# A change to a kernel

A Trainium2 kernel in Tile for eight cores. Each change is traced through the code before it is run; then its result is given, and at the end why.

## The inputs

From the reference program:

~~~python
kernel_name = 'mk_prb_d1_jaxref_r8_ec47f4'
_drawn_inputs = setup_float32
def setup_float32(seed: int=0):
    np.random.seed(seed)
    _w = jnp.asarray
    def _L0_attn_setup():
        import jax, jax.numpy as jnp
        import numpy as np
        import math
        N_HEADS = 16
        def _rope_cache(seq_len, head_dim, dtype):
            half = head_dim // 2
            inv_freq = 1.0 / 10000.0 ** (jnp.arange(half, dtype=jnp.float32) / half)
            t = jnp.arange(seq_len, dtype=jnp.float32)
            freqs = jnp.einsum('t,f->tf', t, inv_freq)
            cos = jnp.repeat(jnp.cos(freqs), 2, axis=-1).astype(dtype)
            sin = jnp.repeat(jnp.sin(freqs), 2, axis=-1).astype(dtype)
            return (cos, sin)
        def _rotate_half(x):
            x1 = x[..., ::2]
            x2 = x[..., 1::2]
            return jnp.stack((-x2, x1), axis=-1).reshape(x.shape)
        key = jax.random.key(0)
        ks = jax.random.split(key, 5)
        B, T, D = (2, 256, 256)
        s = 1.0 / math.sqrt(D)
        return {'x': jax.random.normal(ks[0], (B, T, D), dtype=jnp.float32), 'Wq': jax.random.normal(ks[1], (D, D), dtype=jnp.float32) * s, 'Wk': jax.random.normal(ks[2], (D, D), dtype=jnp.float32) * s, 'Wv': jax.random.normal(ks[3], (D, D), dtype=jnp.float32) * s, 'Wo': jax.random.normal(ks[4], (D, D), dtype=jnp.float32) * s}
    _L0_attn_in = _L0_attn_setup()
    def _L0_ffn_setup():
        import jax, jax.numpy as jnp
        import numpy as np
        BF16 = jnp.bfloat16
        E4M3 = jnp.float8_e4m3fn
        FEATURES = 256
        HIDDEN = 1024
        B, S = (4, 256)
        def _qdot(x, w, out_dtype=BF16):
            return jnp.dot(x.astype(E4M3), w.astype(E4M3), preferred_element_type=out_dtype)
        key = jax.random.key(0)
        k1, k2, k3 = jax.random.split(key, 3)
        x = jax.random.normal(k1, (B, S, FEATURES), dtype=BF16)
        w_gating = jax.random.normal(k2, (2, FEATURES, HIDDEN), dtype=jnp.float32) / np.sqrt(FEATURES)
        w_linear = jax.random.normal(k3, (HIDDEN, FEATURES), dtype=jnp.float32) / np.sqrt(HIDDEN)
        return {'x': x, 'w_gating': w_gating, 'w_linear': w_linear}
    _L0_ffn_in = _L0_ffn_setup()
    _d = {'L0_attn_x': _L0_attn_in['x'], 'L0_attn_Wq': _L0_attn_in['Wq'], 'L0_attn_Wk': _L0_attn_in['Wk'], 'L0_attn_Wv': _L0_attn_in['Wv'], 'L0_attn_Wo': _L0_attn_in['Wo'], 'L0_ffn_w_gating': _L0_ffn_in['w_gating'], 'L0_ffn_w_linear': _L0_ffn_in['w_linear']}
    _x0 = _d['L0_attn_x']
    _d['L0_attn_x'] = jax.random.normal(jax.random.fold_in(jax.random.key(0), 1), (4, 512, 256), dtype=_x0.dtype)
    del _x0
    return _d
def setup_float32(seed=0):
    import zlib
    import numpy as np
    out = dict(_drawn_inputs(seed))
    spreads = {}
    factors = {}
    for name, (base, spread) in spreads.items():
        noise = np.random.default_rng([zlib.crc32(name.encode()), seed]).standard_normal(out[name].shape)
        drawn = base * np.exp(spread * noise) if base else spread * noise
        out[name] = jnp.asarray(drawn.astype(out[name].dtype))
    for name, factor in factors.items():
        out[name] = (out[name] * factor).astype(out[name].dtype)
    return out
def setup_inputs():
    return {k: jnp.asarray(v).astype(jnp.bfloat16) for k, v in setup_float32(0).items()}
~~~

## The kernel

This version passes the check below.

~~~python
import numpy as np
from concourse import mybir
from concourse.libnrt import CoreAddress, get_dma_mask_from_physical
from concourse.replica_groups import logical_to_physical_core_id
BF = mybir.dt.bfloat16
F16 = mybir.dt.float16
F32 = mybir.dt.float32
U16 = mybir.dt.uint16
ALU = mybir.AluOpType
ACT = mybir.ActivationFunctionType
MAGIC = 1.5 * 2.0 ** 30
EPS = 1e-5
SQ = 2.0 ** -8
def input_shard_spec():
    return {
        "L0_attn_x": (("core_a", "core_b"), None, None),
        "L0_attn_Wq": ("hbm", None),
        "L0_attn_Wk": ("hbm", None),
        "L0_attn_Wv": ("hbm", None),
        "L0_attn_Wo": (None, "hbm"),
        "L0_ffn_w_gating": (None, None, "hbm"),
        "L0_ffn_w_linear": ("hbm", None),
    }
def route(arm, rank):
    tgt = logical_to_physical_core_id(arm.logical - arm.logical % 8 + rank, arm.node_id_4)
    pc = CoreAddress.from_physical(tgt)
    return dict(pid=pc.pnc, routing_id=pc.rid, dma_engine_mask=get_dma_mask_from_physical(int(arm) % 128, tgt))
def consts():
    perm = np.zeros((128, 256), np.float32)
    for h in range(8):
        for j in range(16):
            perm[16 * h + j, 32 * h + j] = 1.0
        for i in range(8):
            perm[16 * h + 2 * i + 1, 32 * h + 16 + 2 * i] = -1.0
            perm[16 * h + 2 * i, 32 * h + 16 + 2 * i + 1] = 1.0
    ident = np.eye(128, dtype=np.float32)
    fold = np.zeros((128, 128), np.float32)
    for a in range(4):
        for s in range(32):
            for r in range(32):
                if s % 16 == r % 16:
                    fold[32 * a + s, 32 * a + r] = 1.0
    inv = 1.0 / 10000.0 ** (np.arange(8, dtype=np.float32) / 8)
    fr = np.arange(512, dtype=np.float32)[None, :] * inv[:, None]
    cos = np.repeat(np.cos(fr), 2, axis=0)
    sin = np.repeat(np.sin(fr), 2, axis=0)
    table = np.tile(np.concatenate([cos, sin], axis=0), (4, 1))
    return np.concatenate([ident, perm, fold, table], axis=1).astype(np.float16)
def kernel(tc, ins, outs):
    nc = tc.nc
    x, out = ins["L0_attn_x"], outs[0]
    wq, wk, wv, wo = (ins["L0_attn_" + n] for n in ("Wq", "Wk", "Wv", "Wo"))
    wg, wl = ins["L0_ffn_w_gating"], ins["L0_ffn_w_linear"]
    cdram = nc.inline_tensor(consts())
    with tc.sbuf_pool(name="sbuf", bufs=1) as sb, tc.psum_pool(name="ps", bufs=1) as ps:
        big = lambda n: ps.tile([128, 2, 512], F32, name=n, tag="big", bufs=3)
        acc = lambda n: ps.tile([128, 512], F32, name=n, tag="acc", bufs=2)
        xt = [sb.tile([128, 256], BF, name=f"x{t}") for t in range(4)]
        cst = sb.tile([128, 1024], F16, name="cst")
        wk_s, wq_s, wv_s = (sb.tile([128, 256], BF, name=n) for n in ("wk_s", "wq_s", "wv_s"))
        wo_s = sb.tile([128, 2, 128], BF, name="wo_s")
        wg_s = sb.tile([128, 2, 2, 512], BF, name="wg_s")
        wl_s = sb.tile([128, 4, 256], BF, name="wl_s")
        for t in range(4):
            nc.sync.dma_start(out=xt[t][:], in_=x[0, t * 128:(t + 1) * 128, :])
        nc.scalar.dma_start(out=cst[:, 0:512], in_=cdram[:, 0:512])
        nc.scalar.dma_start(out=wk_s[:], in_=wk[:, :])
        nc.scalar.dma_start(out=wq_s[:], in_=wq[:, :])
        nc.sync.dma_start(out=cst[:, 512:1024], in_=cdram[:, 512:1024])
        nc.sync.dma_start(out=wv_s[:], in_=wv[:, :])
        nc.sync.dma_start(out=wg_s[:, 0], in_=wg[0].rearrange("(c p) n -> p c n", p=128))
        nc.sync.dma_start(out=wg_s[:, 1], in_=wg[1].rearrange("(c p) n -> p c n", p=128))
        nc.sync.dma_start(out=wl_s[:], in_=wl[:, :].rearrange("(c p) d -> p c d", p=128))
        nc.sync.dma_start(out=wo_s[:], in_=wo[:, :].rearrange("(c p) k -> p c k", p=128))
        ident, perm, fold, table = cst[:, 0:128], cst[:, 128:384], cst[:, 384:512], cst[:, 512:1024]
        epst = sb.tile([128, 1], F32, name="epst")
        nc.gpsimd.memset(epst[:], EPS)
        ones = sb.tile([128, 32], BF, name="ones")
        nc.gpsimd.memset(ones[:], 1.0)
        vp = sb.tile([128, 4, 8, 32], BF, name="vp")
        nc.gpsimd.memset(vp[:, :, :, 16:32], 0.0)
        wop = sb.tile([128, 2, 8, 32], BF, name="wop")
        nc.gpsimd.memset(wop[:, :, :, 16:32], 0.0)
        st = sb.tile([128, 4, 6], F32, name="st")
        mv = sb.tile([128, 4, 2], F32, name="mv")
        lnv = sb.tile([128, 4], F32, name="lnv")
        rstd = sb.tile([128, 4], F32, name="rstd")
        xnT = sb.tile([128, 2, 512], F16, name="xnT")
        xqT = sb.tile([128, 2, 512], F16, name="xqT")
        xn = [sb.tile([128, 256], F16, name=f"xn{t}") for t in range(4)]
        for t2 in range(2):
            for t in (2 * t2, 2 * t2 + 1):
                nc.vector.bn_stats(out=st[:, t, :], in_=xt[t][:])
                nc.vector.bn_aggr(out=mv[:, t, :], in_=st[:, t, :])
            s2 = slice(2 * t2, 2 * t2 + 2)
            nc.scalar.activation(out=lnv[:, s2], in_=mv[:, s2, 1], func=ACT.Ln, bias=epst[:], scale=1.0)
            nc.scalar.activation(out=rstd[:, s2], in_=lnv[:, s2], func=ACT.Exp, scale=-0.5)
            for t in (2 * t2, 2 * t2 + 1):
                nc.vector.tensor_scalar(out=xn[t][:], in0=xt[t][:], scalar1=mv[:, t, 0:1], scalar2=rstd[:, t:t + 1],
                                        op0=ALU.subtract, op1=ALU.mult)
                tp = ps.tile([128, 2, 128], F16, name="tp", tag="acc", bufs=2)
                for c in range(2):
                    nc.tensor.transpose(tp[:, c, :], xn[t][:, c * 128:(c + 1) * 128], ident)
                nc.scalar.copy(out=xnT[:, :, t * 128:(t + 1) * 128], in_=tp[:])
        for t2 in range(2):
            s = slice(256 * t2, 256 * t2 + 256)
            nc.vector.tensor_scalar(out=xqT[:, :, s], in0=xnT[:, :, s], scalar1=SQ, scalar2=None, op0=ALU.mult)
            nc.vector.tensor_scalar(out=xqT[:, :, s].bitcast(U16), in0=xqT[:, :, s].bitcast(U16), scalar1=MAGIC, scalar2=MAGIC,
                                    op0=ALU.add, op1=ALU.subtract)
        wT = {}
        for n, w_s in (("k", wk_s), ("q", wq_s)):
            p = acc("w" + n)
            for c in range(2):
                nc.tensor.matmul(p[:, c * 256:(c + 1) * 256], w_s[:, c * 128:(c + 1) * 128], perm, start=True, stop=True)
            wT[n] = sb.tile([128, 512], BF, name="wT" + n)
            nc.vector.tensor_copy(out=wT[n][:], in_=p[:])
        p = acc("wvp")
        for c in range(2):
            nc.tensor.matmul(p[:, c * 128:(c + 1) * 128], wv_s[:, c * 128:(c + 1) * 128], ident, start=True, stop=True)
        wvT = sb.tile([128, 256], BF, name="wvT")
        nc.vector.tensor_copy(out=wvT[:], in_=p[:, 0:256])
        kp = sb.tile([128, 2, 512], BF, name="kp")
        kf = sb.tile([128, 2, 512], BF, name="kf")
        qp = sb.tile([128, 2, 512], BF, name="qp")
        def proj(n, dst):
            p = big("pr" + n)
            for g in range(2):
                for c in range(2):
                    nc.tensor.matmul(p[:, g, :], wT[n][:, c * 256 + g * 128:c * 256 + (g + 1) * 128], xnT[:, c, :], start=c == 0, stop=c == 1)
                nc.vector.tensor_tensor(out=dst[:, g, :], in0=p[:, g, :], in1=table, op=ALU.mult)
        proj("k", kp)
        p = big("fk")
        for g in range(2):
            nc.tensor.matmul(p[:, g, :], fold, kp[:, g, :], start=True, stop=True)
            nc.scalar.copy(out=kf[:, g, :], in_=p[:, g, :])
        proj("q", qp)
        p = acc("pv")
        for kb in range(4):
            for c in range(2):
                nc.tensor.matmul(p[:, kb * 128:(kb + 1) * 128], xnT[:, c, kb * 128:(kb + 1) * 128], wvT[:, c * 128:(c + 1) * 128], start=c == 0, stop=c == 1)
        nc.vector.tensor_copy(out=vp[:, :, :, 0:16], in_=p[:].rearrange("p (k h d) -> p k h d", k=4, h=8))
        wgq = sb.tile([128, 2, 2, 512], F16, name="wgq")
        wlq = sb.tile([128, 4, 256], F16, name="wlq")
        for u in range(2):
            nc.gpsimd.tensor_scalar(out=wgq[:, u], in0=wg_s[:, u], scalar1=SQ, scalar2=None, op0=ALU.mult)
            nc.vector.tensor_scalar(out=wgq[:, u].bitcast(U16), in0=wgq[:, u].bitcast(U16), scalar1=MAGIC, scalar2=MAGIC, op0=ALU.add, op1=ALU.subtract)
        nc.gpsimd.tensor_scalar(out=wlq[:], in0=wl_s[:], scalar1=SQ, scalar2=None, op0=ALU.mult)
        nc.vector.tensor_scalar(out=wlq[:].bitcast(U16), in0=wlq[:].bitcast(U16), scalar1=MAGIC, scalar2=MAGIC, op0=ALU.add, op1=ALU.subtract)
        hx = [sb.tile([128, 256], BF, name=f"hx{t}") for t in range(4)]
        for t in range(4):
            nc.gpsimd.tensor_scalar(out=hx[t][:], in0=xt[t][:], scalar1=0.5, scalar2=None, op0=ALU.mult)
        nc.gpsimd.tensor_copy(out=wop[:, :, :, 0:16], in_=wo_s[:].rearrange("p c (h j) -> p c h j", h=8))
        p = acc("wop")
        for g in range(2):
            for c in range(2):
                nc.tensor.matmul(p[:, g * 256 + c * 128:g * 256 + (c + 1) * 128], wop[:, c, 4 * g:4 * g + 4, :].rearrange("p h j -> p (h j)"), ident, start=True, stop=True)
        woT = sb.tile([128, 2, 256], BF, name="woT")
        nc.vector.tensor_scalar(out=woT[:].rearrange("p g d -> p (g d)"), in0=p[:], scalar1=2.0 ** -16, scalar2=None, op0=ALU.mult)
        attn = [sb.tile([128, 512], BF, name=f"attn{g}") for g in range(2)]
        for g in range(2):
            o_ps, l_ps = acc(f"o{g}"), acc(f"l{g}")
            for pr in range(2):
                for ch, blocks in enumerate((((0, 0),), ((1, 0), (3, 384)), ((2, 0),))):
                    width = sum(512 - 128 * kb for kb, _ in blocks)
                    s_ps = big("s")
                    pt = sb.tile([128, 2, 512], BF, name="pt", tag="pt", bufs=6)
                    for kb, off in blocks:
                        n = 512 - 128 * kb
                        for i in range(2):
                            a = 2 * pr + i
                            nc.tensor.matmul(s_ps[:, i, off:off + n], kf[32 * a:32 * a + 32, g, kb * 128:(kb + 1) * 128],
                                             qp[32 * a:32 * a + 32, g, kb * 128:512], start=True, stop=True, tile_position=(32 * a, 0))
                    nc.scalar.activation(out=pt[:, :, 0:width], in_=s_ps[:, :, 0:width], func=ACT.Exp, scale=0.25)
                    for kb, off in blocks:
                        nc.gpsimd.affine_select(out=pt[:, :, off:off + 128], in_=pt[:, :, off:off + 128], pattern=[[0, 2], [1, 128]],
                                                compare_op=ALU.is_ge, fill=0.0, base=0, channel_multiplier=-1)
                    for kb, off in blocks:
                        n = 512 - 128 * kb
                        for i in range(2):
                            a = 2 * pr + i
                            for dst, w in ((o_ps, vp[:, kb, 4 * g + a, :]), (l_ps, ones[:])):
                                nc.tensor.matmul(dst[32 * a:32 * a + 32, kb * 128:512], w, pt[:, i, off:off + n], start=kb == 0, stop=kb == 2,
                                                 skip_group_check=True, tile_position=(0, 32 * a))
            rl = sb.tile([128, 512], F32, name="rl", tag="rl", bufs=2)
            nc.vector.reciprocal(out=rl[:], in_=l_ps[:])
            nc.vector.tensor_tensor(out=attn[g][:], in0=o_ps[:], in1=rl[:], op=ALU.mult)
        act = sb.tile([128, 4, 512], F16, name="act")
        for i in range(4):
            p = big("ff")
            for u in range(2):
                for c in range(2):
                    nc.tensor.matmul(p[:, u, :], wgq[:, u, c, i * 128:(i + 1) * 128], xqT[:, c, :], start=c == 0, stop=c == 1)
            gt = sb.tile([128, 512], BF, name="gt", tag="gt", bufs=2)
            nc.scalar.activation(out=gt[:], in_=p[:, 0, :], func=ACT.Gelu_apprx_tanh, scale=65536.0)
            nc.vector.scalar_tensor_tensor(out=act[:, i, :], in0=p[:, 1, :], scalar=256.0, in1=gt[:], op0=ALU.mult, op1=ALU.mult)
            nc.vector.tensor_scalar(out=act[:, i, :].bitcast(U16), in0=act[:, i, :].bitcast(U16), scalar1=MAGIC, scalar2=MAGIC, op0=ALU.add, op1=ALU.subtract)
        mine = [sb.tile([128, 256], BF, name=f"mine{t}") for t in range(4)]
        every = [sb.tile([128, 4, 2, 256], BF, name=f"every{t}") for t in range(4)]
        fin = [sb.tile([128, 4, 256], BF, name=f"fin{t}") for t in range(4)]
        for t in range(4):
            p = acc("fo")
            s = slice(t * 128, (t + 1) * 128)
            for g in range(2):
                nc.tensor.matmul(p[:, 0:256], attn[g][:, s], woT[:, g, :], start=g == 0, stop=False)
            for i in range(4):
                nc.tensor.matmul(p[:, 0:256], act[:, i, s], wlq[:, i, :], start=False, stop=i == 3)
            nc.vector.scalar_tensor_tensor(out=mine[t][:], in0=p[:, 0:256], scalar=65536.0, in1=hx[t][:], op0=ALU.mult, op1=ALU.add)
        outv = out[:, :, :].rearrange("b (t p) d -> p b t d", p=128)
        with tc.collective(replica_groups=[list(range(8))], shared_outs=[e[:] for e in every], sems=4) as cc:
            for arm in tc.SwitchCoreId([mybir.EngineType.Pool, mybir.EngineType.SP, mybir.EngineType.DVE], n=128):
                r = arm.logical % 8
                rt = route(arm, 0)
                for t in range(4):
                    cc.remote_dma(every[t][:, r // 2, r % 2, :], mine[t][:], remote_sem=cc.sems[t], **rt)
                if r == 0:
                    tot = sum(bin(get_dma_mask_from_physical(
                        logical_to_physical_core_id(arm.logical + q, arm.node_id_4), int(arm) % 128)).count("1") for q in range(8))
                    for t in range(4):
                        cc.wait_inc(cc.sems[t], tot, acquire=[every[t][:]])
                        nc.vector.tensor_tensor(out=fin[t][:], in0=every[t][:, :, 0, :], in1=every[t][:, :, 1, :], op=ALU.add)
                        nc.sync.dma_start(out=outv[:, :, t, :], in_=fin[t][:])
~~~

## The check

Each version is built for the chip and then run in the instruction-level simulator with its race detector on. The run must end, and the outputs must be finite and agree with the reference within bounds. A version can fail by a data race, a semaphore race, a deadlock, NaN or inf, wrong values, a read of memory that it has not written, or a refusal by the build. The simulator fills memory that was never written with NaN and refuses most reads of bytes that still belong to an earlier tile. Tile gives a tile its slot at its first write; tiles of one tag take their slots in the order in which the code first writes them, while other ready work may be reordered; a deadlock over slots is found when the kernel is built.

## Change 1, to the kernel above

~~~diff
--- before.py
+++ after.py
@@ -1,16 +1,20 @@
 import numpy as np
-from concourse import mybir
+from concourse import bass, mybir
 from concourse.libnrt import CoreAddress, get_dma_mask_from_physical
 from concourse.replica_groups import logical_to_physical_core_id
 BF = mybir.dt.bfloat16
 F16 = mybir.dt.float16
 F32 = mybir.dt.float32
+I32 = mybir.dt.int32
 U16 = mybir.dt.uint16
 ALU = mybir.AluOpType
 ACT = mybir.ActivationFunctionType
+ENG = mybir.EngineType
+AX = mybir.AxisListType
 MAGIC = 1.5 * 2.0 ** 30
 EPS = 1e-5
 SQ = 2.0 ** -8
+SAFE = 1e18
 def input_shard_spec():
     return {
         "L0_attn_x": (("core_a", "core_b"), None, None),
@@ -25,27 +29,24 @@
     tgt = logical_to_physical_core_id(arm.logical - arm.logical % 8 + rank, arm.node_id_4)
     pc = CoreAddress.from_physical(tgt)
     return dict(pid=pc.pnc, routing_id=pc.rid, dma_engine_mask=get_dma_mask_from_physical(int(arm) % 128, tgt))
+def bf16_bits(a):
+    return (a.astype(np.float32).view(np.uint32) >> 16).astype(np.uint16).view(np.float16)
 def consts():
-    perm = np.zeros((128, 256), np.float32)
-    for h in range(8):
-        for j in range(16):
-            perm[16 * h + j, 32 * h + j] = 1.0
-        for i in range(8):
-            perm[16 * h + 2 * i + 1, 32 * h + 16 + 2 * i] = -1.0
-            perm[16 * h + 2 * i, 32 * h + 16 + 2 * i + 1] = 1.0
+    perm = np.zeros((128, 2, 2, 4, 16), np.float32)
+    for g in range(2):
+        for a in range(4):
+            for j in range(16):
+                perm[16 * (2 * a + g) + j, 0, g, a, j] = 1.0
+                perm[16 * (2 * a + g) + (j ^ 1), 1, g, a, j] = 1.0
     ident = np.eye(128, dtype=np.float32)
-    fold = np.zeros((128, 128), np.float32)
-    for a in range(4):
-        for s in range(32):
-            for r in range(32):
-                if s % 16 == r % 16:
-                    fold[32 * a + s, 32 * a + r] = 1.0
+    s = np.arange(128)
+    fold = ((s[:, None] // 32 == s[None, :] // 32) & (s[:, None] % 16 == s[None, :] % 16)).astype(np.float32)
     inv = 1.0 / 10000.0 ** (np.arange(8, dtype=np.float32) / 8)
     fr = np.arange(512, dtype=np.float32)[None, :] * inv[:, None]
     cos = np.repeat(np.cos(fr), 2, axis=0)
-    sin = np.repeat(np.sin(fr), 2, axis=0)
-    table = np.tile(np.concatenate([cos, sin], axis=0), (4, 1))
-    return np.concatenate([ident, perm, fold, table], axis=1).astype(np.float16)
+    sin = np.stack([-np.sin(fr), np.sin(fr)], axis=1).reshape(16, 512)
+    table = np.tile(np.concatenate([cos, sin], axis=0), (4, 1)).astype(np.float16)
+    return np.concatenate([ident.astype(np.float16), bf16_bits(ident), bf16_bits(perm.reshape(128, 256)), bf16_bits(fold), table], axis=1)
 def kernel(tc, ins, outs):
     nc = tc.nc
     x, out = ins["L0_attn_x"], outs[0]
@@ -53,34 +54,46 @@
     wg, wl = ins["L0_ffn_w_gating"], ins["L0_ffn_w_linear"]
     cdram = nc.inline_tensor(consts())
     with tc.sbuf_pool(name="sbuf", bufs=1) as sb, tc.psum_pool(name="ps", bufs=1) as ps:
-        big = lambda n: ps.tile([128, 2, 512], F32, name=n, tag="big", bufs=3)
-        acc = lambda n: ps.tile([128, 512], F32, name=n, tag="acc", bufs=2)
+        big = lambda n: ps.tile([128, 2, 512], F32, name=n, tag="big", bufs=2)
+        ff = lambda n, dt=F32: ps.tile([128, 512], dt, name=n, tag="ff", bufs=2)
+        nc.scalar.preload_act_table_set("natural_log_exp_and_others")
+        every = [sb.tile([128, 4, 2, 256], BF, name=f"every{t}") for t in range(4)]
         xt = [sb.tile([128, 256], BF, name=f"x{t}") for t in range(4)]
-        cst = sb.tile([128, 1024], F16, name="cst")
+        cst = sb.tile([128, 1152], F16, name="cst")
         wk_s, wq_s, wv_s = (sb.tile([128, 256], BF, name=n) for n in ("wk_s", "wq_s", "wv_s"))
         wo_s = sb.tile([128, 2, 128], BF, name="wo_s")
         wg_s = sb.tile([128, 2, 2, 512], BF, name="wg_s")
         wl_s = sb.tile([128, 4, 256], BF, name="wl_s")
         for t in range(4):
-            nc.sync.dma_start(out=xt[t][:], in_=x[0, t * 128:(t + 1) * 128, :])
-        nc.scalar.dma_start(out=cst[:, 0:512], in_=cdram[:, 0:512])
-        nc.scalar.dma_start(out=wk_s[:], in_=wk[:, :])
-        nc.scalar.dma_start(out=wq_s[:], in_=wq[:, :])
-        nc.sync.dma_start(out=cst[:, 512:1024], in_=cdram[:, 512:1024])
+            eng = nc.sync if t % 2 == 0 else nc.scalar
+            eng.dma_start(out=xt[t][:], in_=x[0, t * 128:(t + 1) * 128, :])
+        nc.scalar.dma_start(out=cst[:, 0:640], in_=cdram[:, 0:640])
+        nc.sync.dma_start(out=wk_s[:], in_=wk[:, :])
+        nc.sync.dma_start(out=wq_s[:], in_=wq[:, :])
+        nc.sync.dma_start(out=cst[:, 640:1152], in_=cdram[:, 640:1152])
         nc.sync.dma_start(out=wv_s[:], in_=wv[:, :])
         nc.sync.dma_start(out=wg_s[:, 0], in_=wg[0].rearrange("(c p) n -> p c n", p=128))
         nc.sync.dma_start(out=wg_s[:, 1], in_=wg[1].rearrange("(c p) n -> p c n", p=128))
         nc.sync.dma_start(out=wl_s[:], in_=wl[:, :].rearrange("(c p) d -> p c d", p=128))
         nc.sync.dma_start(out=wo_s[:], in_=wo[:, :].rearrange("(c p) k -> p c k", p=128))
-        ident, perm, fold, table = cst[:, 0:128], cst[:, 128:384], cst[:, 384:512], cst[:, 512:1024]
+        id16 = cst[:, 0:128]
+        idbf, perm, fold = (cst[:, a:b].bitcast(BF) for a, b in ((128, 256), (256, 512), (512, 640)))
+        table = cst[:, 640:1152]
+        warm = sb.tile([128, 512], BF, name="warm")
+        nc.vector.memset(warm[:], 0.0)
         epst = sb.tile([128, 1], F32, name="epst")
         nc.gpsimd.memset(epst[:], EPS)
-        ones = sb.tile([128, 32], BF, name="ones")
-        nc.gpsimd.memset(ones[:], 1.0)
+        ones = sb.tile([128, 2, 32], BF, name="ones")
+        nc.gpsimd.memset(ones[:], 0.0)
+        for g in range(2):
+            nc.gpsimd.memset(ones[:, g, 16 * g:16 * g + 16], 1.0)
+        col1 = sb.tile([128, 1], BF, name="col1")
+        nc.gpsimd.memset(col1[:], 1.0)
         vp = sb.tile([128, 4, 8, 32], BF, name="vp")
-        nc.gpsimd.memset(vp[:, :, :, 16:32], 0.0)
-        wop = sb.tile([128, 2, 8, 32], BF, name="wop")
-        nc.gpsimd.memset(wop[:, :, :, 16:32], 0.0)
+        nc.gpsimd.memset(vp[:], 0.0)
+        for i in range(12):
+            p = ff("warmp")
+            nc.tensor.matmul(p[:], warm[:, 0:128], warm[:], start=True, stop=True)
         st = sb.tile([128, 4, 6], F32, name="st")
         mv = sb.tile([128, 4, 2], F32, name="mv")
         lnv = sb.tile([128, 4], F32, name="lnv")
@@ -100,70 +113,73 @@
                                         op0=ALU.subtract, op1=ALU.mult)
                 tp = ps.tile([128, 2, 128], F16, name="tp", tag="acc", bufs=2)
                 for c in range(2):
-                    nc.tensor.transpose(tp[:, c, :], xn[t][:, c * 128:(c + 1) * 128], ident)
+                    nc.tensor.transpose(tp[:, c, :], xn[t][:, c * 128:(c + 1) * 128], id16)
                 nc.scalar.copy(out=xnT[:, :, t * 128:(t + 1) * 128], in_=tp[:])
-        for t2 in range(2):
-            s = slice(256 * t2, 256 * t2 + 256)
-            nc.vector.tensor_scalar(out=xqT[:, :, s], in0=xnT[:, :, s], scalar1=SQ, scalar2=None, op0=ALU.mult)
-            nc.vector.tensor_scalar(out=xqT[:, :, s].bitcast(U16), in0=xqT[:, :, s].bitcast(U16), scalar1=MAGIC, scalar2=MAGIC,
-                                    op0=ALU.add, op1=ALU.subtract)
         wT = {}
         for n, w_s in (("k", wk_s), ("q", wq_s)):
-            p = acc("w" + n)
+            p = ff("w" + n, BF)
             for c in range(2):
-                nc.tensor.matmul(p[:, c * 256:(c + 1) * 256], w_s[:, c * 128:(c + 1) * 128], perm, start=True, stop=True)
+                pv = p[:, c * 256:(c + 1) * 256].rearrange("p (ga v j) -> p v ga j", v=2, j=16)
+            for v in range(2):
+                nc.tensor.transpose(pv[:, v], w_s[:, c * 128:(c + 1) * 128], perm[:, v * 128:(v + 1) * 128])
             wT[n] = sb.tile([128, 512], BF, name="wT" + n)
             nc.vector.tensor_copy(out=wT[n][:], in_=p[:])
-        p = acc("wvp")
+        p = ff("wvp", BF)
         for c in range(2):
-            nc.tensor.matmul(p[:, c * 128:(c + 1) * 128], wv_s[:, c * 128:(c + 1) * 128], ident, start=True, stop=True)
+            nc.tensor.transpose(p[:, c * 128:(c + 1) * 128], wv_s[:, c * 128:(c + 1) * 128], idbf)
         wvT = sb.tile([128, 256], BF, name="wvT")
         nc.vector.tensor_copy(out=wvT[:], in_=p[:, 0:256])
         kp = sb.tile([128, 2, 512], BF, name="kp")
         kf = sb.tile([128, 2, 512], BF, name="kf")
         qp = sb.tile([128, 2, 512], BF, name="qp")
-        def proj(n, dst):
-            p = big("pr" + n)
-            for g in range(2):
+        fk = {}
+        for g in range(2):
+            for n, dst in (("k", kp), ("q", qp)):
+                p = ps.tile([128, 512], F32, name="pr", tag="acc", bufs=2)
                 for c in range(2):
-                    nc.tensor.matmul(p[:, g, :], wT[n][:, c * 256 + g * 128:c * 256 + (g + 1) * 128], xnT[:, c, :], start=c == 0, stop=c == 1)
-                nc.vector.tensor_tensor(out=dst[:, g, :], in0=p[:, g, :], in1=table, op=ALU.mult)
-        proj("k", kp)
-        p = big("fk")
-        for g in range(2):
-            nc.tensor.matmul(p[:, g, :], fold, kp[:, g, :], start=True, stop=True)
-            nc.scalar.copy(out=kf[:, g, :], in_=p[:, g, :])
-        proj("q", qp)
-        p = acc("pv")
+                    nc.tensor.matmul(p[:], wT[n][:, c * 256 + g * 128:c * 256 + (g + 1) * 128], xnT[:, c, :], start=c == 0, stop=c == 1)
+                nc.vector.tensor_tensor(out=dst[:, g, :], in0=p[:], in1=table, op=ALU.mult)
+                if n == "k":
+                    p = ps.tile([128, 512], F32, name="fk", tag="acc", bufs=2)
+                    nc.tensor.matmul(p[:], fold, kp[:, g, :], start=True, stop=True)
+                    nc.scalar.copy(out=kf[:, g, :], in_=p[:])
+        p = ff("pv")
         for kb in range(4):
             for c in range(2):
                 nc.tensor.matmul(p[:, kb * 128:(kb + 1) * 128], xnT[:, c, kb * 128:(kb + 1) * 128], wvT[:, c * 128:(c + 1) * 128], start=c == 0, stop=c == 1)
-        nc.vector.tensor_copy(out=vp[:, :, :, 0:16], in_=p[:].rearrange("p (k h d) -> p k h d", k=4, h=8))
+        vrow = vp[:].rearrange("p k h d -> p (k h d)")
+        vdst = bass.AP(tensor=vrow.tensor, offset=vrow.offset, ap=[vrow.ap[0], [64, 16], [48, 2], [1, 16]])
+        nc.vector.tensor_copy(out=vdst, in_=p[:].rearrange("p (k g d) -> p k g d", k=16, g=2))
+        def quant(ap):
+            nc.vector.tensor_scalar(out=ap.bitcast(U16), in0=ap.bitcast(U16), scalar1=MAGIC, scalar2=MAGIC, op0=ALU.add, op1=ALU.subtract)
         wgq = sb.tile([128, 2, 2, 512], F16, name="wgq")
         wlq = sb.tile([128, 4, 256], F16, name="wlq")
+        nc.vector.tensor_scalar(out=xqT[:], in0=xnT[:], scalar1=SQ, scalar2=None, op0=ALU.mult)
+        quant(xqT[:])
         for u in range(2):
-            nc.gpsimd.tensor_scalar(out=wgq[:, u], in0=wg_s[:, u], scalar1=SQ, scalar2=None, op0=ALU.mult)
-            nc.vector.tensor_scalar(out=wgq[:, u].bitcast(U16), in0=wgq[:, u].bitcast(U16), scalar1=MAGIC, scalar2=MAGIC, op0=ALU.add, op1=ALU.subtract)
-        nc.gpsimd.tensor_scalar(out=wlq[:], in0=wl_s[:], scalar1=SQ, scalar2=None, op0=ALU.mult)
-        nc.vector.tensor_scalar(out=wlq[:].bitcast(U16), in0=wlq[:].bitcast(U16), scalar1=MAGIC, scalar2=MAGIC, op0=ALU.add, op1=ALU.subtract)
+            nc.vector.tensor_scalar(out=wgq[:, u], in0=wg_s[:, u], scalar1=SQ, scalar2=None, op0=ALU.mult)
+            quant(wgq[:, u])
+        nc.vector.tensor_scalar(out=wlq[:], in0=wl_s[:], scalar1=SQ, scalar2=None, op0=ALU.mult)
+        quant(wlq[:])
         hx = [sb.tile([128, 256], BF, name=f"hx{t}") for t in range(4)]
         for t in range(4):
-            nc.gpsimd.tensor_scalar(out=hx[t][:], in0=xt[t][:], scalar1=0.5, scalar2=None, op0=ALU.mult)
-        nc.gpsimd.tensor_copy(out=wop[:, :, :, 0:16], in_=wo_s[:].rearrange("p c (h j) -> p c h j", h=8))
-        p = acc("wop")
+            nc.vector.tensor_scalar(out=hx[t][:], in0=xt[t][:], scalar1=0.5, scalar2=None, op0=ALU.mult)
+        p = ff("wop", BF)
+        for c in range(2):
+            nc.tensor.transpose(p[:, c * 128:(c + 1) * 128], wo_s[:, c, :], idbf)
+        woT = sb.tile([128, 256], BF, name="woT")
+        nc.vector.tensor_scalar(out=woT[:], in0=p[:, 0:256], scalar1=2.0 ** -16, scalar2=None, op0=ALU.mult)
+        attn = sb.tile([128, 512], BF, name="attn")
+        o_ps = ps.tile([128, 512], F32, name="o_ps", tag="acc", bufs=2)
+        l_ps = ps.tile([128, 512], F32, name="l_ps", tag="acc", bufs=2)
         for g in range(2):
-            for c in range(2):
-                nc.tensor.matmul(p[:, g * 256 + c * 128:g * 256 + (c + 1) * 128], wop[:, c, 4 * g:4 * g + 4, :].rearrange("p h j -> p (h j)"), ident, start=True, stop=True)
-        woT = sb.tile([128, 2, 256], BF, name="woT")
-        nc.vector.tensor_scalar(out=woT[:].rearrange("p g d -> p (g d)"), in0=p[:], scalar1=2.0 ** -16, scalar2=None, op0=ALU.mult)
-        attn = [sb.tile([128, 512], BF, name=f"attn{g}") for g in range(2)]
-        for g in range(2):
-            o_ps, l_ps = acc(f"o{g}"), acc(f"l{g}")
-            for pr in range(2):
-                for ch, blocks in enumerate((((0, 0),), ((1, 0), (3, 384)), ((2, 0),))):
-                    width = sum(512 - 128 * kb for kb, _ in blocks)
+            for ch, blocks in enumerate((((0, 0),), ((1, 0), (3, 384)), ((2, 0),))):
+                width = sum(512 - 128 * kb for kb, _ in blocks)
+                pts = []
+                for pr in range(2):
                     s_ps = big("s")
                     pt = sb.tile([128, 2, 512], BF, name="pt", tag="pt", bufs=6)
+                    pts.append(pt)
                     for kb, off in blocks:
                         n = 512 - 128 * kb
                         for i in range(2):
@@ -174,40 +190,87 @@
                     for kb, off in blocks:
                         nc.gpsimd.affine_select(out=pt[:, :, off:off + 128], in_=pt[:, :, off:off + 128], pattern=[[0, 2], [1, 128]],
                                                 compare_op=ALU.is_ge, fill=0.0, base=0, channel_multiplier=-1)
-                    for kb, off in blocks:
-                        n = 512 - 128 * kb
-                        for i in range(2):
-                            a = 2 * pr + i
-                            for dst, w in ((o_ps, vp[:, kb, 4 * g + a, :]), (l_ps, ones[:])):
-                                nc.tensor.matmul(dst[32 * a:32 * a + 32, kb * 128:512], w, pt[:, i, off:off + n], start=kb == 0, stop=kb == 2,
-                                                 skip_group_check=True, tile_position=(0, 32 * a))
-            rl = sb.tile([128, 512], F32, name="rl", tag="rl", bufs=2)
-            nc.vector.reciprocal(out=rl[:], in_=l_ps[:])
-            nc.vector.tensor_tensor(out=attn[g][:], in0=o_ps[:], in1=rl[:], op=ALU.mult)
+                for kb, off in blocks:
+                    n = 512 - 128 * kb
+                    for dst, w in ((o_ps, lambda h: vp[:, kb, h, :]), (l_ps, lambda h: ones[:, g, :])):
+                        for a in range(4):
+                            nc.tensor.matmul(dst[32 * a:32 * a + 32, kb * 128:512], w(2 * a + g), pts[a // 2][:, a % 2, off:off + n],
+                                             start=g == 0 and kb == 0, stop=g == 1 and kb == 2, skip_group_check=True, tile_position=(0, 32 * a))
+        gff = sb.tile([128, 2, 4, 512], BF, name="gff")
+        for i in range(4):
+            for u in range(2):
+                p = ff("gf")
+                for c in range(2):
+                    nc.tensor.matmul(p[:], wgq[:, u, c, i * 128:(i + 1) * 128], xqT[:, c, :], start=c == 0, stop=c == 1)
+                nc.vector.tensor_scalar(out=gff[:, u, i, :], in0=p[:], scalar1=65536.0 if u == 0 else 256.0, scalar2=None, op0=ALU.mult)
+        lnl = sb.tile([128, 512], F32, name="lnl")
+        rl = sb.tile([128, 512], F32, name="rl")
+        lmax = sb.tile([128, 2], F32, name="lmax")
+        safe = sb.tile([128, 1], BF, name="safe")
+        nc.scalar.activation(out=lnl[:], in_=l_ps[:], func=ACT.Ln)
+        nc.scalar.activation(out=rl[:], in_=lnl[:], func=ACT.Exp, scale=-1.0, accum_out=lmax[:, 1:2])
+        nc.vector.reduce_max(out=lmax[:, 0:1], in_=l_ps[:], axis=AX.X)
+        nc.vector.tensor_tensor(out=attn[:], in0=o_ps[:], in1=rl[:], op=ALU.mult)
+        lind = sb.tile([128, 2], F32, name="lind")
+        nc.vector.tensor_scalar(out=lind[:], in0=lmax[:], scalar1=SAFE, scalar2=None, op0=ALU.is_lt)
+        nc.vector.tensor_tensor(out=safe[:], in0=lind[:, 0:1], in1=lind[:, 1:2], op=ALU.mult)
+        cnt = ff("cnt")
+        nc.tensor.matmul(cnt[0:1, 0:1], safe[:], col1[:], start=True, stop=True)
+        flag = sb.tile([1, 1], I32, name="flag")
+        nc.vector.tensor_copy(out=flag[:], in_=cnt[0:1, 0:1])
         act = sb.tile([128, 4, 512], F16, name="act")
+        gt = sb.tile([128, 4, 512], BF, name="gt")
         for i in range(4):
-            p = big("ff")
-            for u in range(2):
-                for c in range(2):
-                    nc.tensor.matmul(p[:, u, :], wgq[:, u, c, i * 128:(i + 1) * 128], xqT[:, c, :], start=c == 0, stop=c == 1)
-            gt = sb.tile([128, 512], BF, name="gt", tag="gt", bufs=2)
-            nc.scalar.activation(out=gt[:], in_=p[:, 0, :], func=ACT.Gelu_apprx_tanh, scale=65536.0)
-            nc.vector.scalar_tensor_tensor(out=act[:, i, :], in0=p[:, 1, :], scalar=256.0, in1=gt[:], op0=ALU.mult, op1=ALU.mult)
-            nc.vector.tensor_scalar(out=act[:, i, :].bitcast(U16), in0=act[:, i, :].bitcast(U16), scalar1=MAGIC, scalar2=MAGIC, op0=ALU.add, op1=ALU.subtract)
+            nc.scalar.activation(out=gt[:, i, :], in_=gff[:, 0, i, :], func=ACT.Gelu_apprx_tanh)
+            nc.vector.tensor_tensor(out=act[:, i, :], in0=gff[:, 1, i, :], in1=gt[:, i, :], op=ALU.mult)
+            quant(act[:, i, :])
+        engines = (ENG.SP, ENG.Pool, ENG.Activation, ENG.PE, ENG.DVE)
+        ok = nc.values_load(flag[0:1, 0:1], engines=engines, min_val=0, max_val=128)
+        with tc.If(ok < 128):
+            strip = sb.tile([128, 896], F32, name="strip")
+            nc.gpsimd.memset(strip[:], 0.0)
+            nc.gpsimd.affine_select(out=strip[:], in_=strip[:], pattern=[[-1, 896]], compare_op=ALU.is_ge, fill=-1e30,
+                                    base=384, channel_multiplier=1)
+            with tc.For_i(0, 512, 128) as u:
+                qs = bass.ds(u, 128)
+                o2 = ff("o2")
+                for h in range(8):
+                    a, g = h // 2, h % 2
+                    s2 = big("s2")
+                    qsl = sb.tile([128, 128], BF, name="qsl", tag="qsl", bufs=2)
+                    nc.vector.tensor_copy(out=qsl[32 * a:32 * a + 32, :], in_=qp[32 * a:32 * a + 32, g, qs])
+                    nc.tensor.matmul(s2[:, 0, :], qsl[32 * a:32 * a + 32, :], kf[32 * a:32 * a + 32, g, :], start=True, stop=True, tile_position=(32 * a, 0))
+                    sm = sb.tile([128, 512], F32, name="sm", tag="sm", bufs=2)
+                    nc.vector.tensor_tensor(out=sm[:], in0=s2[:, 0, :], in1=strip[:, bass.ds(384 - u, 512)], op=ALU.add)
+                    rm = sb.tile([128, 3], F32, name="rm", tag="rm", bufs=2)
+                    nc.vector.reduce_max(out=rm[:, 0:1], in_=sm[:], axis=AX.X)
+                    nc.vector.tensor_scalar(out=rm[:, 1:2], in0=rm[:, 0:1], scalar1=-0.25, scalar2=None, op0=ALU.mult)
+                    pe = sb.tile([128, 512], F32, name="pe", tag="pe", bufs=2)
+                    nc.scalar.activation(out=pe[:], in_=sm[:], func=ACT.Exp, scale=0.25, bias=rm[:, 1:2], accum_out=rm[:, 2:3])
+                    nc.vector.reciprocal(out=rm[:, 0:1], in_=rm[:, 2:3])
+                    pb = sb.tile([128, 512], BF, name="pb", tag="pb", bufs=2)
+                    nc.vector.tensor_scalar(out=pb[:], in0=pe[:], scalar1=rm[:, 0:1], scalar2=None, op0=ALU.mult)
+                    pT = ps.tile([128, 512], BF, name="pT", tag="big", bufs=2)
+                    for kb in range(4):
+                        nc.tensor.transpose(pT[:, kb * 128:(kb + 1) * 128], pb[:, kb * 128:(kb + 1) * 128], idbf)
+                    pTs = sb.tile([128, 512], BF, name="pTs", tag="pTs", bufs=2)
+                    nc.vector.tensor_copy(out=pTs[:], in_=pT[:])
+                    for kb in range(4):
+                        nc.tensor.matmul(o2[32 * a:32 * a + 32, 0:128], vp[:, kb, h, :], pTs[:, kb * 128:(kb + 1) * 128],
+                                         start=g == 0 and kb == 0, stop=g == 1 and kb == 3, skip_group_check=True, tile_position=(0, 32 * a))
+                nc.vector.tensor_copy(out=attn[:, qs], in_=o2[:, 0:128])
         mine = [sb.tile([128, 256], BF, name=f"mine{t}") for t in range(4)]
-        every = [sb.tile([128, 4, 2, 256], BF, name=f"every{t}") for t in range(4)]
         fin = [sb.tile([128, 4, 256], BF, name=f"fin{t}") for t in range(4)]
         for t in range(4):
-            p = acc("fo")
+            p = ff("fo")
             s = slice(t * 128, (t + 1) * 128)
-            for g in range(2):
-                nc.tensor.matmul(p[:, 0:256], attn[g][:, s], woT[:, g, :], start=g == 0, stop=False)
             for i in range(4):
-                nc.tensor.matmul(p[:, 0:256], act[:, i, s], wlq[:, i, :], start=False, stop=i == 3)
+                nc.tensor.matmul(p[:, 0:256], act[:, i, s], wlq[:, i, :], start=i == 0, stop=False)
+            nc.tensor.matmul(p[:, 0:256], attn[:, s], woT[:], start=False, stop=True)
             nc.vector.scalar_tensor_tensor(out=mine[t][:], in0=p[:, 0:256], scalar=65536.0, in1=hx[t][:], op0=ALU.mult, op1=ALU.add)
         outv = out[:, :, :].rearrange("b (t p) d -> p b t d", p=128)
         with tc.collective(replica_groups=[list(range(8))], shared_outs=[e[:] for e in every], sems=4) as cc:
-            for arm in tc.SwitchCoreId([mybir.EngineType.Pool, mybir.EngineType.SP, mybir.EngineType.DVE], n=128):
+            for arm in tc.SwitchCoreId([ENG.Pool, ENG.SP, ENG.DVE], n=128):
                 r = arm.logical % 8
                 rt = route(arm, 0)
                 for t in range(4):
~~~

### Trace

1. The hunks, in order.
 - Imports and constants: `bass`, `I32`, `ENG`, `AX`, `SAFE`.
 - `consts()`: `perm` becomes two permutations, sin becomes signed, bf16 bit patterns are stored as fp16; `cst` grows to 1152 columns.
 - Pools: `big` drops to 2 slots, a new PSUM tag `ff` has 2, and `acc` keeps 2 for `tp`, `pr`, `fk`, `o_ps`, `l_ps`. `every` moves up.
 - Loads: x is split over two queues and constants are re-sliced.
 - Memsets: `warm`, `ones[128,2,32]`, `col1` and all of `vp`; 12 warm-up matmuls go into `ff`.
 - Weight transposes: `wk`, `wq`, `wvp` and `wop` become bf16 transposes into `ff`.
 - Projection: per g, into `acc` tiles.
 - V scatter: through a hand-built `bass.AP`.
 - Quantisation: moved to DVE.
 - Attention: both g accumulate into one `o_ps`/`l_ps`.
 - FFN gate: results go to `gff` in SBUF.
 - Softmax inverse by Ln/Exp, a safety flag, and a `tc.If` fallback.
 - Output: one attention matmul after four FFN matmuls. The collective changes only in names.

2. PSUM total. `big` is [128,2,512] F32 = 4096 B, two banks, times 2 slots = 4 banks. `ff` is 2 and `acc` is 2. The sum is 8 banks, exactly the 8 of 2 KiB each that the Trainium skill's PSUM page gives. It fits.

3. Constants. Widths are 128 + 128 + 256 + 128 + 512 = 1152. Slices: `id16` 0:128, `idbf` 128:256, `perm` 256:512, `fold` 512:640, `table` 640:1152. The two loads, 0:640 and 640:1152, cover all of them. 1.0 in bf16 is 0x3f80, an exact top half, so the bit view loses nothing. This matches the slices used.

4. Warm-up and the `ff` slots. `for i in range(12): p = ff("warmp")` writes [128,512] F32, a full 2048 B bank, from `warm`, which `nc.vector.memset(warm[:], 0.0)` fills first. Twelve tiles alternate over slots 0 and 1, so tile 10 ends in slot 0 and tile 11 in slot 1. The thirteenth tile of the tag, `wk`, then takes a slot whose bytes a `warmp` tile wrote, and `wq` likewise.

5. Weight transposes, k. The lines are:
 `for c in range(2):`
 `    pv = p[:, c * 256:(c + 1) * 256].rearrange("p (ga v j) -> p v ga j", v=2, j=16)`
 `for v in range(2):`
 `    nc.tensor.transpose(pv[:, v], w_s[:, c * 128:(c + 1) * 128], perm[:, v * 128:(v + 1) * 128])`
 The v loop stands at the same indentation as the c loop. By hand: c=0 binds `pv` to columns 0:256 and issues nothing. c=1 rebinds `pv` to columns 256:512. Then v=0 runs with c still 1, writing columns 256 + 32·ga + 0..15 for ga 0..7. v=1 writes 256 + 32·ga + 16..31. Together they fill columns 256..511, and no instruction writes columns 0..255.

6. Does anything read the missing half? `nc.vector.tensor_copy(out=wT[n][:], in_=p[:])` reads all 512 bf16 columns, 1024 B. The written bytes are 512..1023; bytes 0..511 of this tile have no writer under the name `p`. The most recent write of those bytes in the slot belongs to `warmp` (step 4). The check refuses most reads of bytes that still belong to an earlier tile. No schedule avoids this, since no write for the half exists. The same happens for `q`.

7. Might the transposes themselves reach columns 0..255? The PSUM page says a 1- or 2-byte transpose writes aligned pairs at the addresses of the pattern when innermost runs are even and start on a 4-byte boundary. Runs here are 16 elements starting at multiples of 16 elements, 32 B, so each element lands at its own address. That page also says such a transpose clears the bank's written-bits, which changes bits and not data. Nothing fills the low half.

8. Would the build refuse this place first? The transposes have bf16 input and bf16 output; the page allows transposes to write the input dtype uncast. The permutation stands in the identity's place as bf16, and `pv[:, v]` holds 8·16 = 128 columns per partition. No printed line makes either operand illegal. `wvp` and `wop` have the transpose inside their c loop and cover columns 0:256, and their copies read only `p[:, 0:256]`; they are complete.

9. Consequence downstream, had the read gone through: `wT[n][:, c * 256 + g * 128:...]` for c=0 feeds the first projection matmul of every g, so K and Q would lose the first 128 input features. The values would be wrong as well, but later than the read.

10. V scatter. `vdst` has offsets 64·k + 48·g + d. Head h = 2a+g needs 32h + 16g = 64a + 48g, which agrees, and k from 0 to 15 covers 4 key blocks times 4 a. The last element is 15·64 + 48 + 15 = 1023, inside the row of 1024. The partition step is `vrow.ap[0]`, one row.

11. Attention accumulation. `start=g == 0 and kb == 0` covers the full 512 columns of each quadrant once; later blocks 1, 3, 2 and the whole of g=1 add. `ones[:, g, :]` gives the sum for rows 16g..16g+15 of each quadrant and adds zero elsewhere, so every row of `l_ps` is positive. Score pairs of different row tiles go to `s_ps[:, 0]` and `s_ps[:, 1]`, different banks, so the row-tile collision the PSUM page warns of does not arise inside a pair.

12. RoPE. `perm` puts x[j] at rows 0..15 and x[j^1] at 16..31; signed sin gives -sin for even j. `fold` adds both halves of k into both halves, so qp·kf is rotated q times rotated k. The layout is sound once `wT` is complete.

13. Flag and fallback. `lmax` column 0 comes from `reduce_max` and column 1 from `accum_out`, both written before `lind`. `cnt[0:1, 0:1]` is written by its matmul before the copy to `flag`. The `If` body reads `strip` at 384-u to 896-u for u = 0..384, i.e. 0 to 896, in bounds. `qsl` is read only on the 32 partitions just written. Nothing here comes before step 6.

14. Output. `start=i == 0` opens the FFN sum, `attn` closes it with `stop=True`, and the range 0:256 is fully written before `mine` reads it. The collective's counts are unchanged.

15. Forecast. The certain fault, and the earliest, is the copy of `p[:]` into `wT["k"]` over columns 0..255 that no transpose of that tile wrote, while the slot still holds `warmp` bytes. Wrong K and Q would be its later form. The expected failure is a refused read of bytes left by another tile.

Verdict before the run: it reads memory that it has not written, or goes out of bounds (chance of passing: 2 in 100).

### Result

The version read memory that it had not written, or went out of bounds.

~~~text
concourse.bass_interp.WorkerFailure: Worker process crashed during simulation: 1 (exit code 1), 2 (exit code 1), 3 (exit code 1), 4 (exit code 1), 5 (exit code 1), 6 (exit code 1), 7 (exit code 1), 8 (exit code 1)
Worker 1 raised RuntimeError: Attempt to read data for psum tensor wk_208 (id: 17) accessed memory that's potentially conflicting with
- warmp_162 (line 58, id: 11)
(The other workers' errors are in this exception's `raised`, and on stderr.)
~~~

## Trying a fix

Steps 5 and 6 found this fault. The message names wk_208, the tile of ff("w" + n, BF), and warmp_162, the warm-up tile whose bytes lie under the unwritten columns 0 to 255. All eight workers stop on it. The v loop has to run once for each c, for k and for q.

~~~diff
--- before.py
+++ after.py
@@ -121,6 +121,6 @@
             for c in range(2):
                 pv = p[:, c * 256:(c + 1) * 256].rearrange("p (ga v j) -> p v ga j", v=2, j=16)
-            for v in range(2):
-                nc.tensor.transpose(pv[:, v], w_s[:, c * 128:(c + 1) * 128], perm[:, v * 128:(v + 1) * 128])
+                for v in range(2):
+                    nc.tensor.transpose(pv[:, v], w_s[:, c * 128:(c + 1) * 128], perm[:, v * 128:(v + 1) * 128])
             wT[n] = sb.tile([128, 512], BF, name="wT" + n)
             nc.vector.tensor_copy(out=wT[n][:], in_=p[:])
~~~

With the v loop inside the c loop, four transposes of 128 columns fill all 512 columns before the copy reads them, for k and q alike. No tile or slot is added, so PSUM stays at 8 banks. The remaining risk is what the early stop hid: the Ln/Exp inverse, the fallback branch with its register offsets, and the eight-core exchange have not yet run to the end. Steps 10 to 14 found them sound. Chance of passing: 88 in 100.

The patched version passed the check.

The run confirms the patch: both halves of `p` are now written before the copy into `wT`, for k and q. It was not run on a chip. The patch cures the fault and gives up nothing; the code shows no other place to mend. "All eight workers stop on it" goes too far: eight workers crashed, but only worker 1's error is printed. "Steps 10 to 14 found them sound" goes too far as well: step 13 checks that the flag's inputs are written and that the offsets are in bounds, not the values of the Ln/Exp inverse, and step 14 says of the exchange only that its counts are unchanged. The pass does not show whether the `tc.If` fallback was taken, so that branch is not proven.

## Why change 1 failed

The rule that decides the case is the check's own: most reads of bytes that still belong to an earlier tile are refused, and the copy of `p[:]` into `wT` is such a read. Before the change the matmul stood inside `for c in range(2):` and wrote `p[:, c * 256:(c + 1) * 256]`, so all 512 columns had a writer before the copy.

A chip would be harmed too, by the code: the low half of `wT` would come from stale bytes, so K and Q would be wrong (not run).

The trace in hindsight. The forecast was right; steps 4, 5 and 6 decided it.

Step 9 holds, for a reason it does not give: the leftover bytes are what the matmul of `warm` wrote, and `nc.vector.memset(warm[:], 0.0)` makes them zeros. The c = 0 matmuls would add nothing, so K and Q would lose the first 128 input features.

Step 8's question whether the build refuses first is settled: the run reached simulation. Its view that a permutation may stand in the identity's place rested on no printed rule; the patched version keeps that operand, and the `pv[:, v]` output with it, and passed.

To carry over. When a nested loop around PSUM writes is edited, run its indices by hand and compare the union of written columns with what the following copy reads, above all where the slot was used before.
